# A change to a kernel

A Trainium2 kernel in raw Bass. Each change is traced through the code before it is run; then its result is given, and at the end why.

## The inputs

From the reference program:

~~~python
kernel_name = 'mk_sandwich_d1_jaxref_r4_3cd17d'
~~~

The reference program's inputs, by name, type and shape:

~~~text
L0_attn_x: float32 [4, 2048, 256]
L0_attn_qkv_w: float32 [768, 256]
L0_attn_proj_w: float32 [256, 256]
L0_attn_proj_b: float32 [256]
L0_attn_curvature: float32 [1, 4, 1, 1]
L0_ffn_ln_gamma: float32 [256]
L0_ffn_ln_beta: float32 [256]
L0_ffn_mu: float32 [256, 16, 16]
L0_ffn_scale: float32 [1]
L0_ffn_w1: float32 [16, 256, 64]
L0_ffn_b1: float32 [16, 64]
L0_ffn_w2: float32 [16, 64, 256]
L0_ffn_b2: float32 [16, 256]
~~~

## The kernel

This version passes the check below. Parts that the changes do not touch are left out, as marked.

~~~python
from contextlib import ExitStack
import concourse.bass as bass
from concourse import mybir
F32 = mybir.dt.float32
BF16 = mybir.dt.bfloat16
ALU = mybir.AluOpType
ACT = mybir.ActivationFunctionType
AX_X = mybir.AxisListType.X
B, T, C = 4, 2048, 256
P = 128
NT = T // P
H, HD = 16, 16
G = 4
NG = H // G
N_STD, N_COS, N_HYP = 6, 6, 4
E, S, HID = 16, 16, 64
SLOTS = E * S
KROWS = 6 * HD + 6
PW = HD + 1
HW3 = 3 * PW
QT = 512
NQT = T // QT
JB = QT // P
BIG = 1e30
LN_EPS = 1e-5
ARG_MIN = 1.0 + 1.1920929e-07
COS_G, MIX_G, STD_G, HYP_G = 2, 1, 0, 3
MAX_HEADS = {STD_G: 4, MIX_G: 2, COS_G: 0, HYP_G: 4}
UNITS = [(qt, kb) for qt in range(NQT) for kb in range(JB * (qt + 1))]
NU = len(UNITS)
PLAIN = [(g, qt, kb) for g in (COS_G, MIX_G, STD_G) for qt, kb in UNITS]
NP = len(PLAIN)
BSLOT = 2 * NP
NSLOT = B * BSLOT
NK = B * NU
HYP_FIRST, HYP_LAST = 6, NSLOT - 2
PERIOD = ("log", "root", "values", "dist", "logdist", "inverse")
PACE = 2
LOADING = {HYP_G: 40, MIX_G: 40, STD_G: 74}
STEPS, TIGHT = (0, 2, 3, 5, 6, 8, 9), (0, 1, 2, 2, 3, 4, 5)
SIDE_US, EARLY_US, EARLY = 2.1, 3.0, 6
TAKE_US, ADD_US, CHUNK_US, MISC_US = 0.68, 1.1, 0.6, 0.69
def stack_rows():
    rows, row = [], 0
    for n in (3, 2, 1):
        rows += [("k", HD * row, 0, HD * n), ("k", 6 * HD + row, 3 * HD, n)]
        rows += [("q", HD * to, HD * (3 - n), HD) for to in range(row, row + n)]
        rows.append(("q", 6 * HD + row, 3 * HD + 3 - n, n))
        row += n
    return rows
STACK_ROWS = stack_rows()
STACK_DMAS = len(STACK_ROWS)
def chain_steps(b, qt):
# ... lines 54 to 59 stand in the diff
    at, where = {}, {}
    for m, (what, n) in enumerate(order):
        s = HYP_FIRST + m * (HYP_LAST - HYP_FIRST) // (len(order) - 1)
        if (what, n) == ("values", NK - 1):
            s += 1
        if n >= 0:
            at.setdefault(s, []).append((what, n))
# ... lines 67 to 73 stand in the diff
        for h in range(G):
            s = where["log", n] - 4 + h // 2
            flow[s].append(("take", n, h))
            load[s] += TAKE_US
        load[where["root", n] + 1] += ADD_US
    for b in range(B):
        for qt in range(NQT):
            n = b * NU + UNITS.index((qt, 0))
            s = where["inverse", n - 1] + 3 if n else where["inverse", 0] - 1
            assert s + 1 <= where["inverse", n] + 1
            for h in range(G):
                flow[s + h // 2].append(("spread", b, qt, h))
                load[s + h // 2] += MISC_US
            chain[b, qt] = s - chain_steps(b, qt)[-1]
    ends = []
    for b in range(B):
        for g in range(NG):
            for qt in range(NQT):
                kb = JB * (qt + 1) - 1
# ... lines 93 to 99 stand in the diff
        assert tile < 2 or ends[tile - 2][0] + 1 < s
        flow[s + 1].append(("untranspose", tile))
        load[s + 1] += 2 * MISC_US
    tiles = []
    for b in range(B):
        for qt in range(NQT):
            for g in (HYP_G, STD_G, MIX_G):
                due = chain[b, qt] if g == HYP_G else plain_slot(b, g, qt, 0) - 3
                free = {HYP_G: (b - 1) * BSLOT + 2 * NP * 2 // 3, MIX_G: b * BSLOT, STD_G: b * BSLOT}[g]
                some = [("chunk", b, g, qt, j, c, h) for j in range(JB) for c in range(qt + 1)
                        for h in range(MAX_HEADS[g])]
                if g != HYP_G:
                    some += [("split", b, g, qt)] + [("rows", b, g, qt, hp) for hp in range(MAX_HEADS[g] // 2)]
                tiles.append((due, g, 0 if b == 0 else free + LOADING[g], some))
    s, left = 0, EARLY_US
    while tiles:
        ready = [t for t in tiles if t[2] <= s]
        if not ready:
            s += 1
            left = SIDE_US - load[s]
            continue
        tile = min(ready, key=lambda t: t[:2])
        tiles.remove(tile)
        for task in tile[3]:
            while left <= 0:
                s += 1
                left += (EARLY_US if s < EARLY else SIDE_US) - load[s]
            assert s <= tile[0], (task, s, tile[0])
            flow[s].append(task)
            left -= 2.0 if task[0] == "split" else CHUNK_US
    return flow, chain, ends
U = 4
FAC = 12
BANKED = ("chunk", "rows", "spread", "untranspose", "take")
def build_constants(nc, ctx, d):
# ... lines 135 to 138 left out
    k["identb"] = sb("identb", [P, P], BF16)
# ... lines 140 to 142 left out
    k["neg_lowb"] = sb("neg_lowb", [P, P], BF16)
# ... lines 144 to 149 left out
    k["root"] = sb("root", [P, N_HYP])
    return k
def block_constants(nc, ctx, k, d):
# ... lines 153 to 155 left out
    with nc.Block() as block:
        @block.sync
        def _(sp):
            sp.dma_start(k["curv"][:, :], d["curv"].partition_broadcast(P)).then_inc(curv_loaded, 16)
        @block.gpsimd
        def _(pool):
# ... lines 162 to 171 left out
            made(g.affine_select(out=k["ident"][:, :], in_=k["zero"][:, :], pattern=[[-1, P]],
                                 compare_op=ALU.not_equal, fill=1.0, base=0, channel_multiplier=1))
            made(g.affine_select(out=k["neg_up"][:, :], in_=k["zero"][:, :], pattern=[[1, P]],
                                 compare_op=ALU.is_ge, fill=-BIG, base=0, channel_multiplier=-1))
            made(g.affine_select(out=k["neg_upb"][:, :], in_=k["zero"][:, :], pattern=[[1, P]],
                                 compare_op=ALU.is_ge, fill=-BIG, base=0, channel_multiplier=-1))
            made(g.affine_select(out=k["pos_upb"][:, :], in_=k["zero"][:, :], pattern=[[1, P]],
                                 compare_op=ALU.is_ge, fill=BIG, base=0, channel_multiplier=-1))
            made(g.affine_select(out=k["neg_lowb"][:, :], in_=k["zero"][:, :], pattern=[[-1, P]],
                                 compare_op=ALU.is_ge, fill=-BIG, base=0, channel_multiplier=1))
            made(g.tensor_copy(k["identb"][:, :], k["ident"][:, :]))
        @block.vector
        def _(dve):
# ... lines 185 to 187 left out
        def _(act):
            act.wait_ge(inv_made, 1)
            nc.scalar.activation(k["root"][:, :], k["inv_c"][:, :], ACT.Sqrt)
def block_project(nc, k, d):
    ctx = ExitStack()
    with ctx:
# ... lines 194 to 197 left out
        def sem(name):
            return ctx.enter_context(nc.semaphore("a_" + name))
# ... lines 200 to 224 left out
        halves = [ps(f"half{u}") for u in range(4)]
# ... lines 226 to 230 left out
        w_loaded, x_loaded = sem("w_loaded"), sem("x_loaded")
        filled = sem("filled")
        x_free, bs_done, var_ready, std_ready, rstd_ready = map(
            sem, ["x_free", "bs_done", "var_ready", "std_ready", "rstd_ready"])
        xn_ready, xt_psum, xt_ready, qkv_done, rot_done, qk_ready, v_ready = map(
            sem, ["xn_ready", "xt_psum", "xt_ready", "qkv_done", "rot_done", "qk_ready", "v_ready"])
        roots_ready, fac_step = map(sem, ["roots_ready", "fac_step"])
        sc_done, hi_done, r_done, mid_done, lo_done, aug_done, tp_done, evq_done, evk_done = map(
            sem, ["sc_done", "hi_done", "r_done", "mid_done", "lo_done", "aug_done", "tp_done", "evq_done",
                  "evk_done"])
        v_stored, parts_stored = sem("v_stored"), sem("parts_stored")
        NW = 3
        with nc.Block() as block:
            @block.sync
            def _(sp):
# ... lines 246 to 264 left out
                with sp.Fori(0, B - 1) as b:
                    sequence(b, True)
                sequence(B - 1, False)
                sp.wait_ge(v_stored, 16 * B + 16)
                sp.wait_ge(parts_stored, 32 * B + 32)
            @block.gpsimd
            def _(pool):
# ... lines 272 to 284 left out
                with pool.Fori(0, B) as b:
                    with pool.Fori(0, NT // U) as m:
                        for u in range(U):
# ... lines 288 to 294 left out
                            g.tensor_tensor(qk[:, :, 1, :], t1[:, :, 1, :], t2[:, :, 0, :],
                                            ALU.subtract).then_inc(qk_ready, 1)
# ... lines 297 to 309 left out
            def _(dve):
# ... lines 311 to 315 left out
                with dve.Fori(0, B) as b:
# ... lines 317 to 362 left out
                    step(v.tensor_tensor(rest, aug, AP3[:, :, :, 0], ALU.subtract))
# ... lines 364 to 366 left out
                    step(v.tensor_tensor(AP3[:, :, :, 2], rest, AP3[:, :, :, 1], ALU.subtract))
                    assert steps[0] == FAC
                    with dve.Fori(0, NT // U) as m:
# ... lines 370 to 381 left out
                        for u in range(U):
# ... lines 383 to 385 left out
                            v.tensor_tensor(R[:, u, :, :], QKS[:, u, :, :], stv[u][:, :, 0, 0:HD],
                                            ALU.subtract).then_inc(r_done, 1)
                        for u in range(U):
                            i = b * NT + m * U + u
                            dve.wait_ge(mid_done, i + 1 + U)
                            v.tensor_tensor(stv[u][:, :, 2, 0:HD], R[:, u, :, :], stv[u][:, :, 1, 0:HD],
                                            ALU.subtract).then_inc(lo_done, 1)
# ... lines 393 to 399 left out
            def _(act):
# ... lines 401 to 410 left out
                with act.Fori(0, B) as b:
# ... lines 412 to 460 left out
            def _(pe):
# ... lines 462 to 468 left out
                with pe.Fori(0, B) as b:
# ... lines 470 to 492 left out
                    with pe.Fori(0, NT // U) as m:
                        pe.wait_ge(xt_ready, b * NT + NT + U)
                        pe.wait_ge(rot_done, b * NT + NT + U)
                        for u in range(U):
                            i = b * NT + m * U + u
                            pe.wait_ge(lo_done, i + 1 + U)
                            pe.wait_ge(hi_done, i + 1 + U)
                            pe.wait_ge(mid_done, i + 1 + U)
                            pe.wait_ge(aug_done, i + 1)
                            pe.wait_ge(evq_done, i + 1)
                            pe.wait_ge(evk_done, i + 1)
                            st_ = ST[:, u, :, :].rearrange("p (a x) w -> p a (x w)", x=2)
                            for qk in range(2):
                                bank = (tq_bank, tk_bank)[qk][u]
                                for a in range(H // 2):
                                    ins = t.transpose(bank[0:2 * HW3, a * P:(a + 1) * P], st_[:, 8 * qk + a, :],
                                                      k["identb"][:, :])
                            ins.then_inc(tp_done, 1)
VAR = 5
def layer_norm_stats(nc, dve, stats, st, b, var_ready, std_ready, rstd_ready):
    v = nc.vector
    pick = stats[:, :, :].rearrange("p n s -> p s n")
    v.tensor_tensor(st[:, 0, :], pick[:, 1, :], pick[:, 4, :], ALU.add).then_inc(var_ready, 1)
    v.tensor_tensor(st[:, 1, :], pick[:, 1, :], pick[:, 4, :], ALU.subtract).then_inc(var_ready, 1)
    v.tensor_tensor(st[:, 2, :], pick[:, 2, :], pick[:, 5, :], ALU.add).then_inc(var_ready, 1)
    dve.wait_ge(var_ready, b * VAR + 3)
    v.tensor_tensor(st[:, 4, :], st[:, 1, :], st[:, 1, :], ALU.mult).then_inc(var_ready, 1)
    dve.wait_ge(var_ready, b * VAR + 4)
    v.scalar_tensor_tensor(out=st[:, 3, :], in0=st[:, 4, :], scalar=C / 4.0, in1=st[:, 2, :], op0=ALU.mult,
                           op1=ALU.add).then_inc(var_ready, 1)
    dve.wait_ge(std_ready, b + 1)
    v.reciprocal(st[:, 5, :], st[:, 4, :]).then_inc(rstd_ready, 1)
    dve.wait_ge(rstd_ready, b * 2 + 1)
    v.scalar_tensor_tensor(out=st[:, 0, :], in0=st[:, 0, :], scalar=-0.5, in1=st[:, 5, :], op0=ALU.mult,
                           op1=ALU.mult).then_inc(rstd_ready, 1)
NTILE = B * NG * NQT
MSPLIT = 5
HYP_DVE, HYP_ACT = 5, 5
# ... lines 531 to 537 stand in the diff
    bank_of = {t: n for n, t in enumerate(banked)}
    splits = [t for t in order if t[0] == "split"]
    tile_of = {(b, g, qt): n for n, (_, b, g, qt) in enumerate(ends)}
    diag_hyp = [n for n in range(NK) if UNITS[n % NU][1] >= JB * UNITS[n % NU][0]]
    stack_at, stack_nth, v_at, v_nth = {}, {}, {}, {}
    place = {HYP_G: 0, COS_G: 1, MIX_G: 2, STD_G: 3}
    for b in range(B):
        for g in range(NG):
            stack_at[b, g] = place[g]
            stack_nth[b, g] = sum(x == place[g] for x in stack_at.values())
        place[HYP_G], place[MIX_G], place[STD_G] = place[MIX_G], place[STD_G], place[HYP_G]
        for i, g in enumerate((COS_G, MIX_G, STD_G)):
# ... lines 550 to 555 stand in the diff
            return ctx.enter_context(nc.sbuf_tensor("b_" + name, shape, dt))
        def ps(name, shape, dt=F32):
            return ctx.enter_context(nc.psum_tensor("b_" + name, shape, dt))
        def sem(name):
            return ctx.enter_context(nc.semaphore("b_" + name))
        KS = sb("KS", [P, NG, G, T], BF16)
        QS = sb("QS", [P, NG, G, T], BF16)
        E = sb("E", [P, 2, G, QT])
        EH = sb("EH", [P, 1, G, QT])
        A = sb("A", [P, 3, G, QT])
        M = sb("M", [P, G, QT])
        V = sb("V", [P, 3, NT, G * PW])
        OS = sb("OS", [P, 2, QT])
        YT = sb("YT", [P, 2, JB, G * HD])
        RZ = sb("RZ", [P, 2, JB * G])
        mxp = sb("mxp", [P, JB * G, NQT])
        mrow = sb("mrow", [P, JB * G])
        mres = sb("mres", [P, JB * G])
        mparts = sb("mparts", [P, 2, JB * G, 3], BF16)
        mhyp = sb("mhyp", [P, NT, G])
        hw = sb("hw", [P, 2, NT, G])
        score = [ps(f"score{i}", [P, 2, QT]) for i in range(2)]
        obank = [ps(f"out{i}", [P, QT]) for i in range(2)]
        sbank = [ps(f"side{i}", [P, QT]) for i in range(2)]
        stack_loaded = [sem(f"stack_loaded{s}") for s in range(NG)]
        v_loaded = [sem(f"v_loaded{i}") for i in range(3)]
        y_stored = [sem(f"y_stored{i}") for i in range(2)]
        s_ready, e_ready, x_ready, pv_done, pvh_done, os_ready, side_ready, side_free, banks_filled = map(
            sem, ["s_ready", "e_ready", "x_ready", "pv_done", "pvh_done", "os_ready", "side_ready",
                  "side_free", "banks_filled"])
        storing = sem("storing")
        rz_ready, split_step, least_done, hyp_dve, hyp_act, mask_step = map(
            sem, ["rz_ready", "split_step", "least_done", "hyp_dve", "hyp_act", "mask_step"])
# ... lines 589 to 594 stand in the diff
            return n // NP, *PLAIN[n % NP]
        def first_query(qt, kb):
            return max(0, kb - JB * qt) * P
        def hyp_tile(buf, n, half=None):
            c0 = first_query(*UNITS[n % NU])
            heads = slice(0, G) if half is None else slice(2 * half, 2 * half + 2)
            return buf[:, n % 3 if buf is A else 0, heads, c0:QT]
        with nc.Block() as block:
            @block.sync
            def _(sp):
                def load_stack(b, g, some=range(STACK_DMAS)):
                    at = stack_at[b, g]
                    for i in some:
                        side, to, row, rows = STACK_ROWS[i]
                        part = d["parts_h"][b, "qk".index(side), G * g:G * g + G, :, :]
                        if side == "k" or rows == HD:
                            src = part[:, row:row + rows, :].rearrange("h r t -> r h t")
                        else:
                            src = part[:, row, :].partition_broadcast(rows)
                        sp.dma_start((KS if side == "k" else QS)[to:to + rows, at, :, :], src
                                     ).then_inc(stack_loaded[at], 16)
                def load_v(b, g):
                    sp.dma_start(V[:, v_at[b, g], :, :], d["v_dram"][b, g, :, :, :]).then_inc(v_loaded[v_at[b, g]], 16)
                def wait_products(b, g):
                    if g == HYP_G:
                        sp.wait_ge(pvh_done, (b + 1) * NU + THREE)
                    else:
                        sp.wait_ge(pv_done, plain_slot(b, g, *UNITS[-1]) // 2 + 1 + TWO)
                def wait_scores(b, g):
                    if g == HYP_G:
                        sp.wait_ge(side_free, bank_of["take", (b + 1) * NU - 1, G - 1] + 1 + TWO)
                    else:
                        sp.wait_ge(s_ready, plain_slot(b, g, *UNITS[-1]) + 2)
                def store(tile):
                    _, b, g, qt = ends[tile]
                    sp.wait_ge(side_free, bank_of["untranspose", tile] + 1 + TWO)
                    sp.sem_inc(storing, 1)
                    sp.dma_start(
                        d["y_dram"][b, qt * QT:(qt + 1) * QT, 64 * g:64 * g + 64].rearrange("(j p) c -> p j c", p=P),
# ... lines 634 to 644 left out
                third = 2 * NP // 3
                for s in range(SLOTS_ALL):
                    b, at = s // BSLOT, s % BSLOT
                    for what, n in passes.get(s - 3, []):
                        if what == "values" and n % NU == NU - 1 and n + 1 < NK:
                            wait_products(n // NU, HYP_G)
                            load_v(n // NU + 1, HYP_G)
                    if b < B and at == third + 2:
                        wait_products(b, COS_G)
                        load_v(b, STD_G)
                    if b + 1 < B and at == 2 * third + 2:
                        wait_products(b, MIX_G)
                        load_v(b + 1, COS_G)
                    if 0 < b < B and at == 2:
                        wait_products(b - 1, STD_G)
                        load_v(b, MIX_G)
                    if b + 1 < B:
                        if at == third + 4:
                            wait_scores(b, COS_G)
                        if at == 2 * third + 2:
                            wait_scores(b, MIX_G)
                        paced(at, third + 4, b + 1, COS_G)
                        paced(at, 2 * third + 2, b + 1, HYP_G)
                    if 0 < b < B:
                        if at == 4:
                            wait_scores(b - 1, STD_G)
                            wait_scores(b - 1, HYP_G)
                        paced(at, 4, b, MIX_G)
                        paced(at, 4 + PACE * STACK_DMAS, b, STD_G)
                    for task in flow[s]:
                        if task[0] == "untranspose":
                            store(task[1])
                for i in range(2):
                    sp.wait_ge(y_stored[i], 16 + 16 * (NTILE // 2))
            @block.tensor
            def _(pe):
                t = nc.tensor
                pe.sem_inc(pv_done, TWO)
                pe.sem_inc(pvh_done, THREE)
                pe.wait_ge(banks_filled, 2)
                def scores(s):
                    b, g, qt, kb = plain_unit(s // 2)
                    half, at = s % 2, stack_at[b, g]
                    if (qt, kb, half) == (0, 0, 0):
                        pe.wait_ge(stack_loaded[at], stack_nth[b, g] * 16 * STACK_DMAS)
                    if (kb, half) == (0, 0) and g in (STD_G, MIX_G):
# ... lines 691 to 705 stand in the diff
                    tile = tile_of[b, g, qt]
                    if (qt, kb) == (0, 0):
                        pe.wait_ge(v_loaded[v_at[b, g]], v_nth[b, g] * 16)
                    if kb == 0:
                        before = [m for m, x in enumerate(ends) if (x[2] == HYP_G) == hyp and m < tile]
                        if before:
                            pe.wait_ge(os_ready, before[-1] + 1 + TWO)
                    if hyp:
# ... lines 714 to 719 stand in the diff
                        ins = t.matmul(obank[hyp][32 * h:32 * h + PW, c0:QT],
                                       V[:, v_at[b, g], kb, PW * h:PW * h + PW], probs[:, h, c0:QT],
                                       start=(kb == 0), stop=(kb == JB * (qt + 1) - 1))
                    ins.then_inc(pvh_done if hyp else pv_done, 1)
                def side_task(task):
                    if task[0] == "split":
                        return
                    n = bank_of[task]
                    out = sbank[n % 2]
                    pe.wait_ge(side_free, n - 2 + 1 + TWO)
                    if task[0] == "chunk":
                        _, b, g, qt, j, c, h = task
                        at = stack_at[b, g]
                        if (qt, j, c, h) == (0, 0, 0, 0):
                            pe.wait_ge(stack_loaded[at], stack_nth[b, g] * 16 * STACK_DMAS)
                        diag = c == qt
                        wide = (j + 1) * P if diag else QT
                        q = qt * QT + j * P
                        ins = t.matmul(out[:, 0:wide], QS[0:KROWS, at, h, q:q + P],
                                       KS[0:KROWS, at, h, c * QT:c * QT + wide], start=True, stop=not diag)
                        if diag:
                            mask = k["pos_upb"] if g == HYP_G else k["neg_upb"]
                            ins = t.matmul(out[:, j * P:(j + 1) * P], mask[:, :], k["identb"][:, :],
                                           start=False, stop=True)
                    elif task[0] == "take":
                        _, u, h = task
                        b, qt, kb = hyp_unit(u)
                        at = stack_at[b, HYP_G]
                        c0 = first_query(qt, kb)
                        ins = t.matmul(out[:, c0:QT], KS[0:KROWS, at, h, kb * P:(kb + 1) * P],
                                       QS[0:KROWS, at, h, qt * QT + c0:(qt + 1) * QT], start=True,
                                       stop=True)
                    elif task[0] == "rows":
                        _, b, g, qt, hp = task
                        m = splits.index(("split", b, g, qt))
                        pe.wait_ge(split_step, (m + 1) * MSPLIT)
                        for x in range(2):
                            for j in range(JB):
                                c = (x * JB + j) * P
                                ins = t.transpose(out[:, :].bitcast(BF16)[96:99, c:c + P],
                                                  mparts[:, m % 2, j * G + 2 * hp + x, :], k["identb"][:, :])
                    elif task[0] == "spread":
                        _, b, qt, h = task
                        pe.wait_ge(hyp_act, (b * NQT + qt + 1) * HYP_ACT)
                        for j in range(JB):
                            ins = t.matmul(out[:, j * P:(j + 1) * P],
                                           mhyp[:, qt * JB + j, h:h + 1].to_broadcast([P, P]), k["ident"][:, :],
                                           start=True, stop=True)
                    else:
                        tile = task[1]
                        pe.wait_ge(os_ready, tile + 1 + TWO)
                        for j in range(JB):
                            ins = t.transpose(out[:, j * P:(j + 1) * P], OS[:, tile % 2, j * P:(j + 1) * P],
                                              k["ident"][:, :])
                    ins.then_inc(side_ready, 1)
                scores(0)
                for s in range(SLOTS_ALL):
                    some = (len(flow[s]) + 1) // 2
                    if s + 1 < NSLOT:
# ... lines 779 to 786 stand in the diff
                        if what == "values":
                            values(n, True)
            @block.scalar
            def _(act):
                a = nc.scalar
                act.sem_inc(e_ready, TWO)
                a.preload_act_table_set("natural_log_exp_and_others")
                def largest_scores(b, qt, part):
                    n, m = (b * NQT + qt) * HYP_DVE, (b * NQT + qt) * HYP_ACT
                    j = slice(qt * JB, (qt + 1) * JB)
                    w0, w1 = hw[:, 0, j, :], hw[:, 1, j, :]
                    if part == 1:
                        act.wait_ge(hyp_dve, n + 2)
                        a.activation(w0, w0, ACT.Ln, bias=k["m_one"][:, :]).then_inc(hyp_act, 1)
                        act.wait_ge(hyp_act, m + 1)
                        a.activation(w0, w0, ACT.Exp, scale=0.5).then_inc(hyp_act, 1)
                    elif part == 3:
                        act.wait_ge(hyp_dve, n + 3)
                        a.activation(w1, w1, ACT.Ln).then_inc(hyp_act, 1)
                    elif part == 5:
                        act.wait_ge(hyp_dve, n + 5)
                        a.activation(w1, w1, ACT.Ln).then_inc(hyp_act, 1)
                        act.wait_ge(hyp_act, m + 4)
                        a.activation(mhyp[:, j, :], w1, ACT.Exp, scale=-1.0).then_inc(hyp_act, 1)
                def exp_plain(s):
                    n, half = s // 2, s % 2
                    c0 = first_query(*plain_unit(n)[2:])
                    if half == 0:
                        act.wait_ge(pv_done, n - 2 + 1 + TWO)
                    act.wait_ge(s_ready, s + 1)
                    a.activation(E[:, n % 2, 2 * half:2 * half + 2, c0:QT], score[half][:, :, c0:QT],
                                 ACT.Exp).then_inc(e_ready, 1)
                def log_of_square(n):
                    x = hyp_tile(EH, n)
                    act.wait_ge(sq_done, 2 * n + 2)
                    a.activation(x, x, ACT.Ln, bias=k["m_one"][:, :]).then_inc(ln1_done, 1)
                def root(n):
# ... lines 824 to 831 left out
                def log_of_distance(n):
                    act.wait_ge(ln2_done, n + 1)
                    for h in range(G):
                        x = A[:, n % 3, h, first_query(*UNITS[n % NU]):QT]
                        ins = a.activation(x, x, ACT.Ln, bias=k["eps_dis"][:, :], scale=k["root"][:, h:h + 1])
                    ins.then_inc(ln3_done, 1)
                def inverse(n):
# ... lines 839 to 845 left out
                PASS = {"log": log_of_square, "root": root, "values": hyp_values, "dist": distance,
                        "logdist": log_of_distance, "inverse": inverse}
                for s in range(SLOTS_ALL):
                    if s < NSLOT:
                        exp_plain(s)
                    for what, n in passes.get(s, []):
                        PASS[what](n)
                    for (b, qt), first in chain.items():
                        for part in (1, 3, 5):
                            if s - first == chain_steps(b, qt)[part]:
                                largest_scores(b, qt, part)
            @block.gpsimd
            def _(pool):
                g = nc.gpsimd
                pool.sem_inc(sum_pool, 1)
                def square(n, half):
                    if half == 0:
                        pool.wait_ge(sum_dve, n + 1)
                    else:
                        pool.wait_ge(sum_pool, n + 1)
                    pool.wait_ge(side_free, bank_of["take", n, 2 * half + 1] + 1 + TWO)
                    x = hyp_tile(A, n, half)
                    g.tensor_tensor(hyp_tile(EH, n, half), x, x, ALU.mult).then_inc(sq_done, 1)
                def add_root(n):
                    pool.wait_ge(root_done, n + 1)
                    x = hyp_tile(A, n, 1)
                    g.tensor_tensor(x, x, hyp_tile(EH, n, 1), ALU.add).then_inc(sum_pool, 1)
                def subtract(n, half):
                    b, qt, kb = hyp_unit(n)
                    hh, c0 = slice(2 * half, 2 * half + 2), first_query(qt, kb)
                    if kb == 0:
                        pool.wait_ge(side_free, bank_of["spread", b, qt, G - 1] + 1 + TWO)
                    pool.wait_ge(rec_done, n + 1)
                    x = hyp_tile(A, n, half)
                    ins = g.tensor_tensor(x, x, M[:, hh, c0:QT], ALU.subtract)
                    if kb >= JB * qt:
                        ins.then_inc(mask_step, 1)
                        pool.wait_ge(mask_step, 2 * diag_hyp.index(n) + half + 1)
                        x = A[:, n % 3, hh, c0:c0 + P]
# ... lines 885 to 899 stand in the diff
                dve.sem_inc(os_ready, TWO)
                dve.sem_inc(side_free, TWO)
                dve.sem_inc(sum_dve, 1)
                for bank in obank:
                    v.memset(bank[:, :], 0.0).then_inc(banks_filled, 1)
                def least_a(b, qt, part):
                    n, m = (b * NQT + qt) * HYP_DVE, (b * NQT + qt) * HYP_ACT
                    j = slice(qt * JB, (qt + 1) * JB)
                    w0, w1 = hw[:, 0, j, :], hw[:, 1, j, :]
                    if part == 0:
                        v.tensor_scalar(w1, mhyp[:, j, :], ARG_MIN, None, ALU.max).then_inc(hyp_dve, 1)
                        dve.wait_ge(hyp_dve, n + 1)
                        v.tensor_tensor(w0, w1, w1, ALU.mult).then_inc(hyp_dve, 1)
                    elif part == 2:
                        dve.wait_ge(hyp_act, m + 2)
                        v.tensor_tensor(w1, w1, w0, ALU.add).then_inc(hyp_dve, 1)
                    elif part == 4:
                        dve.wait_ge(hyp_act, m + 3)
                        v.tensor_tensor(w1, w1, k["root"][:, :].unsqueeze(1).to_broadcast([P, JB, G]),
                                        ALU.mult).then_inc(hyp_dve, 1)
                        dve.wait_ge(hyp_dve, n + 4)
                        v.tensor_scalar(w1, w1, 1e-6, None, ALU.add).then_inc(hyp_dve, 1)
                def add_root(n):
                    dve.wait_ge(root_done, n + 1)
                    x = hyp_tile(A, n, 0)
                    v.tensor_tensor(x, x, hyp_tile(EH, n, 0), ALU.add).then_inc(sum_dve, 1)
                def split(b, g, qt, before):
                    m = splits.index(("split", b, g, qt))
                    n = m * MSPLIT
                    nh = MAX_HEADS[g]
                    cols = mxp[:, :, :].rearrange("p (j h) c -> p j h c", h=G)[:, :, 0:nh, 0:qt + 1]
                    row = mrow[:, :].rearrange("p (j h) -> p j h", h=G)[:, :, 0:nh]
                    res = mres[:, :].rearrange("p (j h) -> p j h", h=G)[:, :, 0:nh]
                    part = mparts[:, m % 2, :, :].rearrange("p (j h) a -> p j h a", h=G)[:, :, 0:nh, :]
                    dve.wait_ge(side_free, before + 1 + TWO)
# ... lines 935 to 938 left out
                    v.tensor_tensor(res, row, part[:, :, :, 0], ALU.subtract).then_inc(split_step, 1)
# ... lines 940 to 942 left out
                    v.tensor_tensor(part[:, :, :, 2], res, part[:, :, :, 1], ALU.subtract).then_inc(split_step, 1)
                def side_task(task, before):
# ... lines 945 to 950 left out
                    if task[0] == "chunk":
                        _, b, g, qt, j, c, h = task
                        wide = (j + 1) * P if c == qt else QT
                        v.tensor_reduce(mxp[:, j * G + h, c:c + 1], src[:, 0:wide], AX_X,
                                        ALU.min if g == HYP_G else ALU.max).then_inc(side_free, 1)
                        if g == HYP_G and (j, c, h) == (JB - 1, qt, G - 1):
                            dve.wait_ge(side_free, n + 1 + TWO)
                            v.tensor_reduce(mhyp[:, qt * JB:(qt + 1) * JB, :].rearrange("p j h -> p (j h)"),
                                            mxp[:, :, 0:qt + 1], AX_X, ALU.min).then_inc(least_done, 1)
                            dve.wait_ge(least_done, b * NQT + qt + 1)
                    elif task[0] == "take":
                        _, u, h = task
                        if h == 0:
                            dve.wait_ge(pvh_done, u - 3 + 1 + THREE)
                        c0 = first_query(*UNITS[u % NU])
                        v.tensor_scalar(A[:, u % 3, h, c0:QT], src[:, c0:QT], ARG_MIN, None,
                                        ALU.max).then_inc(side_free, 1)
                    elif task[0] == "rows":
                        _, b, g, qt, hp = task
                        v.tensor_copy(QS[96:99, stack_at[b, g], 2 * hp:2 * hp + 2, qt * QT:(qt + 1) * QT],
                                      src[:, :].bitcast(BF16)[96:99, :].rearrange("p (h t) -> p h t", h=2)
                                      ).then_inc(side_free, 1)
                    elif task[0] == "spread":
                        _, b, qt, h = task
                        if b or qt:
                            dve.wait_ge(sub_done, 2 * (b * NU + UNITS.index((qt, 0))))
                        v.tensor_copy(M[:, h, :], src[:, :]).then_inc(side_free, 1)
                    else:
# ... lines 979 to 983 left out
                        v.tensor_tensor(YT[:, tile % 2, :, :].rearrange("p j (h e) -> p (j h) e", e=HD),
                                        o[:, :, 0:HD], RZ[:, tile % 2, :].unsqueeze(2).to_broadcast(
                                            [P, JB * G, HD]), ALU.mult).then_inc(side_free, 1)
                def evacuate(tile):
                    _, b, g, qt = ends[tile]
                    if g == HYP_G:
                        n = b * NU + UNITS.index((qt, JB * (qt + 1) - 1))
                        dve.wait_ge(pvh_done, n + 1 + THREE)
                    else:
                        n = plain_slot(b, g, qt, JB * (qt + 1) - 1) // 2
                        dve.wait_ge(pv_done, n + 1 + TWO)
                    v.tensor_copy(OS[:, tile % 2, :], obank[g == HYP_G][:, :]).then_inc(os_ready, 1)
                before = -1
                for s in range(SLOTS_ALL):
                    for what, n in passes.get(s - 1, []):
                        if what == "root":
                            add_root(n)
# ... lines 1001 to 1003 left out
                    for task in flow[s]:
                        side_task(task, before)
                        before = bank_of.get(task, before)
# ... lines 1007 to 1010 left out
def block_experts(nc, k, d):
    ctx = ExitStack()
    with ctx:
# ... lines 1014 to 1017 left out
        def sem(name):
            return ctx.enter_context(nc.semaphore("c_" + name))
# ... lines 1020 to 1028 left out
        w1 = sb("w1", [P, 2, E, HID])
        b1T = sb("b1T", [HID, E])
        w2 = sb("w2", [HID, E, C])
# ... lines 1032 to 1063 left out
        (weights, filled, prep, mu_psum, mu_root, x_loaded, y_loaded, out_stored) = map(
            sem, ["weights", "filled", "prep", "mu_psum", "mu_root", "x_loaded", "y_loaded", "out_stored"])
        (yt_psum, yt_ready, ao_psum, ao_ready, bs_done, var_ready, std_ready, rstd_ready) = map(
            sem, ["yt_psum", "yt_ready", "ao_psum", "ao_ready", "bs_done", "var_ready", "std_ready", "rstd_ready"])
        (n_ready, x2_ready, hn_step, hn_root, len_root, xn_a, xn_b, xn_ready) = map(
            sem, ["n_ready", "x2_ready", "hn_step", "hn_root", "len_root", "xn_a", "xn_b", "xn_ready"])
        (xnt_psum, xnt_ready, l_psum, l_ready, nmax_ready, ec_ready, ect_psum, ect_ready) = map(
            sem, ["xnt_psum", "xnt_ready", "l_psum", "l_ready", "nmax_ready", "ec_ready", "ect_psum", "ect_ready"])
        (cmax_ready, cmaxT_psum, cmaxT_ready, cmb_psum, d_sub, d_ready, si_psum, si_step) = map(
            sem, ["cmax_ready", "cmaxT_psum", "cmaxT_ready", "cmb_psum", "d_sub", "d_ready", "si_psum", "si_step"])
        (sit_psum, sit_ready, h_psum, h_ready, hg_ready, sot_psum, sot_ready, so_psum, so_ready) = map(
            sem, ["sit_psum", "sit_ready", "h_psum", "h_ready", "hg_ready", "sot_psum", "sot_ready", "so_psum",
                  "so_ready"])
        (fo_psum, fo_step, fo_ready, n2_ready, out_ready) = map(
            sem, ["fo_psum", "fo_step", "fo_ready", "n2_ready", "out_ready"])
        storing = sem("storing")
        NW = 10 + E
# ... lines 1081 to 1085 left out
        with nc.Block() as block:
            @block.sync
            def _(sp):
# ... lines 1089 to 1106 left out
                for e in range(E):
# ... lines 1108 to 1117 left out
                with sp.Fori(0, B - 1) as b:
# ... lines 1119 to 1123 left out
                store(B - 1)
                sp.wait_ge(out_stored, 16 * ND * (B + 1))
            @block.gpsimd
            def _(pool):
# ... lines 1128 to 1133 left out
                with pool.Fori(0, B) as b:
# ... lines 1135 to 1141 left out
            def _(dve):
# ... lines 1143 to 1159 left out
                with dve.Fori(0, B) as b:
# ... lines 1161 to 1241 left out
                    for m in range(ND):
                        t_ = slice(m * DC, (m + 1) * DC)
                        v.tensor_tensor(D[:, t_, :], L[:, t_, :], si_bank[1][:, 0:SLOTS].unsqueeze(1).to_broadcast(
                            [P, DC, SLOTS]), ALU.subtract).then_inc(d_sub, 1)
# ... lines 1246 to 1255 left out
                    v.tensor_tensor(HT[:, :].rearrange("h (e s) -> h e s", s=S),
                                    et_bank[1][0:HID, 0:SLOTS].rearrange("h (e s) -> h e s", s=S),
                                    b1T[:, :].unsqueeze(2).to_broadcast([HID, E, S]), ALU.add).then_inc(h_ready, 1)
# ... lines 1259 to 1286 left out
            def _(act):
# ... lines 1288 to 1298 left out
                with act.Fori(0, B) as b:
# ... lines 1300 to 1365 left out
            def _(pe):
# ... lines 1367 to 1374 left out
                with pe.Fori(0, B) as b:
# ... lines 1376 to 1446 left out
                    for e in range(E):
# ... lines 1448 to 1451 left out
                    for e in range(E):
# ... lines 1453 to 1470 left out
def build(nc, **d):
    with ExitStack() as ctx:
        d["parts"] = nc.dram_tensor("parts", (B, 2, H // 2, 2 * HW3, T), BF16, kind="Internal").ap()
        d["parts_h"] = d["parts"].rearrange("b q a (x r) t -> b q (a x) r t", x=2)
        d["v_dram"] = nc.dram_tensor("v_dram", (B, NG, P, NT, G * PW), F32, kind="Internal").ap()
        d["y_dram"] = nc.dram_tensor("y_dram", (B, T, C), F32, kind="Internal").ap()
# ... lines 1477 to 1481 left out
def kernel(**inputs):
# ... lines 1483 to 1509 left out
    args["out"] = nc.dram_tensor("out", (B, T, C), F32, kind="ExternalOutput").ap()
# ... lines 1511 to 1513 left out
~~~

## The check

Each version is built for the chip and then run in the instruction-level simulator with its race detector on. The run must end, and the outputs must be finite and agree with the reference within bounds. A version can fail by a data race, a semaphore race, a deadlock, NaN or inf, wrong values, a read of memory that it has not written, or a refusal by the build. The simulator fills memory that was never written with NaN and refuses most reads of bytes that still belong to an earlier tile. The race detector takes semaphore waits and drains, with what follows from them, as order. Queue order serves between TensorE's matmuls and transposes, except in the row-tile case below; on another engine it does not order a compute instruction's write after an earlier compute instruction's read, whatever the distance. It also counts as data races, when nothing orders them, two engines on one PSUM bank and 32-partition quadrant, reads included; two matmuls from different row tiles of one tiling mode into one bank and quadrant; and two Pool instructions in which different Q7 cores both read or both write the same 16 partitions, the cores being counted from each operand's start partition. A wait on an engine's compute instruction covers its earlier compute instructions. Most reads of SBUF or PSUM bytes last written under another tensor's name are refused, padding included.

## Change 1, to the kernel above

~~~diff
--- before.py
+++ after.py
@@ -54,6 +54,11 @@
     return TIGHT if (b, qt) == (0, 0) else STEPS
 def plain_slot(b, g, qt, kb):
     return b * BSLOT + 2 * PLAIN.index((g, qt, kb))
+def on_diagonal(n):
+    _, qt, kb = PLAIN[n % NP]
+    return kb >= JB * qt
+def product_slot(n):
+    return 2 * n + (3 if on_diagonal(n) else 2)
 def hyp_passes():
     order = [(what, n - 1 if what == "values" else n) for n in range(NK) for what in PERIOD]
     order.append(("values", NK - 1))
@@ -67,7 +72,7 @@
             where[what, n] = s
     return at, where
 def side_plan(where):
-    flow = {s: [] for s in range(NSLOT + 4)}
+    flow = {s: [] for s in range(NSLOT + 6)}
     load = {s: 0.0 for s in flow}
     chain = {}
     for n in range(NK):
@@ -93,7 +98,7 @@
                 if g == HYP_G:
                     s = where["values", b * NU + UNITS.index((qt, kb))] + 2
                 else:
-                    s = plain_slot(b, g, qt, kb) + 2
+                    s = product_slot(plain_slot(b, g, qt, kb) // 2)
                 ends.append((s + 1, b, g, qt))
     ends.sort()
     for tile, (s, *_) in enumerate(ends):
@@ -531,7 +536,7 @@
 def block_attend(nc, k, d):
     passes, where = hyp_passes()
     flow, chain, ends = side_plan(where)
-    SLOTS_ALL = NSLOT + 4
+    SLOTS_ALL = NSLOT + 6
     order = [t for s in range(SLOTS_ALL) for t in flow[s]]
     banked = [t for t in order if t[0] in BANKED]
     NB = len(banked)
@@ -550,6 +555,7 @@
             v_at[b, g], v_nth[b, g] = (3 * b + i) % 2, (3 * b + i) // 2 + 1
         v_at[b, HYP_G], v_nth[b, HYP_G] = 2, b + 1
     TWO, THREE = 2, 3
+    masked_halves = [s for s in range(NSLOT) if on_diagonal(s // 2)]
     ctx = ExitStack()
     with ctx:
         def sb(name, shape, dt=F32):
@@ -589,6 +595,7 @@
         sq_done, ln1_done, root_done, sum_dve, sum_pool, ln2_done, ln3_done, rec_done, sub_done = map(
             sem, ["sq_done", "ln1_done", "root_done", "sum_dve", "sum_pool", "ln2_done", "ln3_done", "rec_done",
                   "sub_done"])
+        masked = sem("masked")
         def hyp_unit(n):
             return n // NU, *UNITS[n % NU]
         def plain_unit(n):
@@ -691,15 +698,10 @@
                         pe.wait_ge(side_free, bank_of["rows", b, g, qt, MAX_HEADS[g] // 2 - 1] + 1 + TWO)
                     pe.wait_ge(e_ready, s - 2 + 1 + TWO)
                     c0 = first_query(qt, kb)
-                    masked = kb >= JB * qt
                     for x in range(2):
                         h = 2 * half + x
                         ins = t.matmul(score[half][:, x, c0:QT], KS[0:KROWS, at, h, kb * P:(kb + 1) * P],
-                                       QS[0:KROWS, at, h, qt * QT + c0:(qt + 1) * QT], start=True,
-                                       stop=not masked)
-                        if masked:
-                            ins = t.matmul(score[half][:, x, c0:c0 + P], k["neg_lowb"][:, :],
-                                           k["identb"][:, :], start=False, stop=True)
+                                       QS[0:KROWS, at, h, qt * QT + c0:(qt + 1) * QT], start=True, stop=True)
                     ins.then_inc(s_ready, 1)
                 def values(n, hyp):
                     b, g, qt, kb = (n // NU, HYP_G, *UNITS[n % NU]) if hyp else plain_unit(n)
@@ -714,6 +716,8 @@
                         pe.wait_ge(x_ready, n + 1)
                     else:
                         pe.wait_ge(e_ready, 2 * n + 2 + TWO)
+                        if kb >= JB * qt:
+                            pe.wait_ge(masked, masked_halves.index(2 * n + 1) + 1)
                     c0 = first_query(qt, kb)
                     probs = A[:, n % 3, :, :] if hyp else E[:, n % 2, :, :]
                     for h in range(G):
@@ -779,8 +783,9 @@
                         scores(s + 1)
                     for task in flow[s][:some]:
                         side_task(task)
-                    if s and s % 2 == 0 and s <= NSLOT:
-                        values(s // 2 - 1, False)
+                    for n in range(s // 2 - 1, s // 2):
+                        if 0 <= n < B * NP and s == product_slot(n):
+                            values(n, False)
                     for task in flow[s][some:]:
                         side_task(task)
                     for what, n in passes.get(s - 2, []):
@@ -885,15 +890,27 @@
                         ins = g.tensor_tensor(x, x, k["neg_up"][:, :].unsqueeze(1).to_broadcast([P, 2, P]),
                                               ALU.add)
                     ins.then_inc(sub_done, 1)
-                for n in range(NK + 1):
-                    if n:
-                        add_root(n - 1)
-                    if n < NK:
-                        square(n, 0)
-                        square(n, 1)
-                    if n:
-                        subtract(n - 1, 0)
-                        subtract(n - 1, 1)
+                def cut(s):
+                    n, half = s // 2, s % 2
+                    c0 = first_query(*plain_unit(n)[2:])
+                    x = E[:, n % 2, 2 * half:2 * half + 2, c0:c0 + P]
+                    pool.wait_ge(e_ready, s + 1 + TWO)
+                    g.affine_select(out=x, in_=x, pattern=[[0, 2], [1, P]], compare_op=ALU.is_ge, fill=0.0, base=0,
+                                    channel_multiplier=-1).then_inc(masked, 1)
+                for s in range(SLOTS_ALL):
+                    for what, n in passes.get(s - 1, []):
+                        if what == "root":
+                            add_root(n)
+                    if s - 1 in masked_halves:
+                        cut(s - 1)
+                    for half in range(2):
+                        for what, n in passes.get(s + 3 - half, []):
+                            if what == "log":
+                                square(n, half)
+                    for what, n in passes.get(s - 1, []):
+                        if what == "inverse":
+                            subtract(n, 0)
+                            subtract(n, 1)
             @block.vector
             def _(dve):
                 v = nc.vector
~~~

### Trace

1. The diff, hunk by hunk.
- Hunk 1 adds `on_diagonal` and `product_slot` (2n+3 on the diagonal, 2n+2 otherwise).
- Hunks 2 and 4 lengthen `flow` and `SLOTS_ALL` from NSLOT+4 to NSLOT+6.
- Hunk 3 moves the plain tiles' entries in `ends`.
- Hunks 5 and 6 add the list `masked_halves` and the semaphore `masked`.
- Hunk 7 drops the -BIG matmul into `score`.
- Hunks 8 and 9 make diagonal `values` wait on `masked` and run one slot later.
- Hunk 10 adds `cut` on Pool, writing `E`, and replaces Pool's per-unit loop with a slot loop.

2. Numbers. `UNITS` has 4+8+12+16 = 40 entries, so NU=40, NP=120, BSLOT=240, NSLOT=960, NK=160 and SLOTS_ALL=966. The 961 hyperbolic passes spread over slots 6 to 958, at 952/960 slot per pass; the last `values` moves to 959.

3. Does each plain product still run exactly once? The PE loop tries only n = s//2-1. For s=2n+2 and for s=2n+3 that n is the same, and the equality test picks one of the two. The first unit (qt 0, kb 0) is diagonal and runs at slot 3. n=4 (qt 1, kb 0) is not diagonal and runs at 10. The last, n=479, runs at 961, inside 966. Slots rise with n, so `pv_done` still counts in order.

4. Is the mask the same set? `score` has keys on partitions and queries on columns. In the diagonal block c0 = (kb-JB*qt)*P, so column j and partition p stand for query kb*P+j and key kb*P+p. The `cut` condition is j-p >= 0, keep, else 0. The old matmul gave row m, column n the value `neg_lowb[n,m]`, which is -BIG for m>n. Both drop keys above the query. The pattern `[[0, 2], [1, P]]` repeats over two heads, matching the `[P, 2, P]` view.

5. Could the unmasked exponent spoil a result? Future keys are now exponentiated, and the subtracted maximum covers causal keys only (`neg_upb` in the chunks). A large gap could give a large value, even inf above about 88. The select replaces it rather than multiplying by 0, so an inf would not become NaN in the product. The input scales are not printed; normalised inputs make such a gap unlikely. A small risk stays.

6. Is `cut` legal? `E` is fp32 in SBUF, with input and output the same bytes. Pool touches no PSUM. All operands start at partition 0, so each Q7 core keeps its own 16 partitions.

7. Order around `E`. `cut(s)` waits `e_ready` for s+1+TWO, reached only once exp(s) finishes (TWO is added at the start). exp of the other half writes other heads. Diagonal `values(n)` waits `masked` for the index of 2n+1 plus one; both halves' cuts are counted, since 2n precedes 2n+1. For n=0 the wait is 2. The next writer, exp(2(n+2)), waits `pv_done` for n+1+TWO, so it follows the product and therefore the cut. `masked` has one incrementer. These close the races on `E`.

8. The new Pool order. `add_root(n-1)` falls at root(n-1)+1, `square(n,0)` at log(n)-3, `square(n,1)` at log(n)-2, `subtract(n-1)` at inverse(n-1)+1. root(n-1) lies five passes before log(n), a slot gap of 4 or 5, so `add_root(n-1)` is at log(n)-3 at the latest and comes first in its iteration. `square(n,1)` waits `sum_pool` n+1, which that `add_root` supplies. For n=0 the initial `sem_inc` serves. log(0) is at 6, so the squares fall at iterations 3 and 4; none is lost. The last subtract is at iteration 958, the last cut (959) at 960.

9. Can Pool's slot waits close a cycle?
- `square(n,0)` at log-3 needs takes 0 and 1, at slot log-4; `square(n,1)` needs takes 2 and 3, at log-3, one slot earlier than itself. Its `sum_dve` wait needs DVE's `add_root`, first in that slot.
- Iteration s waits for exp(s-1), in ACT slot s-1. That exp may wait on a diagonal product at PE slot at most s-2, whose last cut is one iteration earlier still.
- ACT's distance pass comes at least one slot after root, and Pool's `add_root` is first in iteration root+1.
- `subtract` at kb=0 waits the spread, which the assertion places at most at inverse+1, its own slot. PE in slot s needs exp(s-1) and cuts of iteration s-1 at most, so it gets there. DVE's spread waits `sub_done` for the previous unit, two iterations earlier.
- The body of `hyp_values` is left out; its pass lies at least two slots after inverse, the subtract one slot after.

No cycle appears.

10. Output bank reuse lost a slot. The last kb of each plain tile is diagonal: product at 2n+3, evacuation at 2n+4. The next tile at qt>0 starts off the diagonal at 2n+4 and waits `os_ready`. Does DVE's evacuation in that slot stand behind side tasks that PE issues after `values`? The DVE call to `evacuate` is left out. Three lines stand before the tasks and four after; the four fit the `least_a` loop shaped like ACT's, leaving three before for `evacuate`. On that fit, DVE evacuates before the slot's tasks, needing only the product of PE slot 2n+3, and PE proceeds. Were it after the tasks, a hang would be possible; this is the least visible link.

11. Tile order in `ends`. The final plain tile ends at 962 and the final hyperbolic tile also at 959+2+1 = 962. Both products are on PE in slot 961, so either sort order evacuates. The untransposes at 963 have keys, since `flow` reaches 965. Tiles two apart include two of one kind, at least 8 slots apart, so the `ends[tile - 2]` assertion holds.

12. Side plan. Untranspose load moves by one slot, which could shift chunk placement slightly against `assert s <= tile[0]`. The totals barely change; the exact margin cannot be formed quickly on paper.

13. Removed matmul. Each `score` head is one full bank of 512 fp32, now one matmul with `start=True, stop=True` over c0:QT, exactly what exp reads. The Trainium skill's PSUM page says a first matmul overwrites its output. The old local name `masked` is gone from `scores`, so the semaphore is not shadowed.

14. Finding. No certain fault. The riskiest new access is `cut` writing `E` between exp and product, closed by `pe.wait_ge(masked, masked_halves.index(2 * n + 1) + 1)` and the `pv_done` wait in `exp_plain`. The residual risks, in order, are the unseen evacuation position (a hang), the plan assertion, and overflow in the unmasked exponent. The forecast is a pass.

Verdict before the run: it passes the check (chance of passing: 85 in 100).

### Result

The version passed the check. It also gave the right result on a Trainium2 chip.

## Why change 1 passed

A near version failed with a data race:

~~~text
RaceCondition: Single-core race (core 0)
WRITE(b_E) without proper synchronization with prior op READ(b_E) which is PE instruction #1455, but this WRITE is only synchronized with PE instructions through #1454.
Prior Instruction I-1763 :  PE Matmult wait:S[b_masked]>=2 out=[dt.float32@b_out0_set:[[512, 17], [1, 512]]] in=[dt.float32@b_E_set:[[4096, 128], [1, 512]], dt.float32@b_V_set:[[3264, 128], [1, 17]]] start_tensor_calc=True stop_tensor_calc=False tile_size=(128, 32) tile_position=(0, 0) 
[cut]
~~~

From that version to this one:

~~~diff
--- before.py
+++ after.py
@@ -784,5 +784,5 @@
                     for task in flow[s][:some]:
                         side_task(task)
-                    for n in (s // 2 - 1, (s - 3) // 2):
+                    for n in range(s // 2 - 1, s // 2):
                         if 0 <= n < B * NP and s == product_slot(n):
                             values(n, False)
~~~

It holds because each plain product is issued exactly once. `product_slot(n)` is 2n+3 on the diagonal and 2n+2 elsewhere. In `range(s // 2 - 1, s // 2)` the only candidate is `s // 2 - 1`, which is n for both slots.

The near version's pair `(s // 2 - 1, (s - 3) // 2)` names n twice when s = 2n+3, so `values` ran twice for a diagonal unit. At an even slot 2n+2 the second entry is n-1, whose product slot is 2n or 2n+1, so nothing repeats.

Each copy increments `pv_done`. Unit 0's first copy brings it to 3, exactly what `act.wait_ge(pv_done, n - 2 + 1 + TWO)` asks before unit 2 overwrites the same half of `E`. The second copy is still to read. This fits the message: the reader, PE #1455, waits `S[b_masked]>=2` and carries `tile_position=(0, 0)`, as unit 0's head 0 does, and the write is ordered only through #1454. Likely #1454 ends the first copy, #1455 begins the second, and the writer is unit 2's exp; the message does not name the writer.

The deciding rule comes from the code: a counted wait protects a buffer only if the count it waits for is reached only after the buffer's last reader.

The trace in hindsight. Step 3 decided it: one candidate, one equality test, so one product per unit. Step 7 closed the reuse of `E` through `pv_done`, the link the near version broke.

One false step, step 2: "The 961 hyperbolic passes". `order` has 961 entries, but `("values", -1)` is dropped by `if n >= 0`, so 960 passes run. Nothing rested on it.

Step 10 rested on left-out lines for where `evacuate` stands and guessed from line counts. The result settles that no hang arises there, that the plan assertions of step 12 hold, and that the overflow of step 5 does no harm on these inputs.

To carry over. When a slot loop is changed to issue some work one slot later, list the candidates it tries at even and at odd slots and check that each unit is issued exactly once, since a repeat also advances the semaphore that frees its buffer.
